# A change to a kernel

A Trainium2 kernel in raw Bass. Each change is traced through the code before it is run; then its result is given, and at the end why.

## The inputs

From the reference program:

~~~python
kernel_name = 'mk_audio_tower_d2_tok_audfeat768_r4_f1310f'
~~~

The reference program's inputs, by name, type and shape:

~~~text
x: float32 [16, 512, 192]
L0_tok_w_qkv: float32 [576, 192]
L0_tok_b_qkv: float32 [576]
L0_tok_w_proj: float32 [192, 192]
L0_tok_b_proj: float32 [192]
L0_attn_qkv_w: float32 [576, 192]
L0_attn_qkv_b: float32 [576]
L0_attn_qkv_B: float32 [576, 192]
L0_attn_proj_w: float32 [192, 192]
L0_attn_proj_b: float32 [192]
L0_attn_proj_B: float32 [192, 192]
L0_ffn_ln1_g: float32 [192]
L0_ffn_ln1_b: float32 [192]
L0_ffn_qkv_w: float32 [192, 576]
L0_ffn_proj_w: float32 [192, 192]
L0_ffn_proj_b: float32 [192]
L0_ffn_ln2_g: float32 [192]
L0_ffn_ln2_b: float32 [192]
L0_ffn_gate_w: float32 [192, 8]
L0_ffn_gate_b: float32 [8]
L0_ffn_w1: float32 [8, 192, 768]
L0_ffn_b1: float32 [8, 768]
L0_ffn_w2: float32 [8, 768, 192]
L0_ffn_b2: float32 [8, 192]
L1_attn_w_qkv: float32 [576, 192]
L1_attn_w_proj: float32 [192, 192]
L1_attn_b_proj: float32 [192]
L1_ffn_w1: float32 [768, 192]
L1_ffn_b1: float32 [768]
L1_ffn_w2: float32 [192, 768]
L1_ffn_b2: float32 [192]
~~~

## The kernel

This version passes the check below. Parts that the changes do not touch are left out, as marked.

~~~python
from contextlib import ExitStack
import numpy as np
import concourse.bass as bass
from concourse import mybir
from concourse.alu_op_type import AluOpType as ALU
ACT = mybir.ActivationFunctionType
F32 = mybir.dt.float32
BF16 = mybir.dt.bfloat16
I32 = mybir.dt.int32
U8 = mybir.dt.uint8
U32 = mybir.dt.uint32
X = mybir.AxisListType.X
P = 128
B = 16
N_IN = 512
C = 192
HEADS = 12
# ... lines 18 to 23 left out
EXPERTS = 8
HIDDEN = 768
HT = HIDDEN // P
T = B * P
TG = 512
NG = T // TG
LN_EPS = 1e-5
SCALE = float(HD) ** -0.5
# ... lines 32 to 34 left out
ROUND = 12582912.0
STREAMS = 2
SHARED = {
# ... lines 38 to 97 left out
def build(nc, x, packed, w1, w2, out):
    with ExitStack() as ctx:
        def sb(name, shape, dt=F32):
            return ctx.enter_context(nc.sbuf_tensor(name, shape, dt))
        sems = {}
        def shared(name):
# ... lines 104 to 106 left out
            part, _, stage = name.partition("_")
            parts = SHARED.get(stage, ())
# ... lines 109 to 114 left out
        def sem(name):
            name = shared(name)[0]
            if name not in sems:
                sems[name] = ctx.enter_context(nc.semaphore(name))
            return sems[name]
        ps = [ctx.enter_context(nc.psum_tensor(f"ps{s}", [P, 4, 512], F32)) for s in range(STREAMS)]
        consts = sb("consts", [P, PACKED])
        def const(name):
            at, rows, cols = OFFSET[name]
            return consts[0:rows, at:at + cols]
        def chunks(name):
            return const(name).rearrange("p (c n) -> p c n", c=2)
        ident = sb("ident", [P, P])
        identb = sb("identb", [P, P], BF16)
# ... lines 129 to 134 stand in the diff
        ARENA = 9984
        FFW_AT = STREAMS * ARENA
        FEAT_AT = FFW_AT + HT * T // 2
        X3_AT = FEAT_AT + 2 * T
        XQ_AT = X3_AT + B * C
        big = sb("big", [P, XQ_AT + T])
        arena = big[:, 0:FFW_AT].rearrange("p (s n) -> p s n", s=STREAMS)
        featT = big[0:HC, FEAT_AT:X3_AT].rearrange("p (c n) -> p c n", c=2)
# ... lines 143 to 167 left out
        def f_take(n, rows=P):
# ... lines 169 to 187 left out
        def tk_take(n, rows=P):
# ... lines 189 to 237 left out
        TILES = 2 * T // P + EXPERTS - 1
        ROW = 2 * C
# ... lines 240 to 242 left out
        EARLY = tuple(range(EXPERTS - 1, 2, -1))
        LATE = (2, 1, 0)
# ... lines 245 to 248 left out
        def e_up(e, k):
            return e_all[:, e, k * HIDDEN:(k + 1) * HIDDEN]
        def e_down(e):
            return e_all[:, e, CHUNKS * HIDDEN:W_ROW].rearrange("p (m z) -> p m z", m=HT)
        def stage_set(at, down_at, up_from):
            parts = [big[:, at + k * HIDDEN:at + (k + 1) * HIDDEN] for k in range(2)] + [up_from]
            return parts, down_at.rearrange("p (m n) -> p m n", m=HT)
        w_stage = [stage_set(XQ_AT, consts[:, HIDDEN:HIDDEN + HT * C], consts[:, 0:HIDDEN]),
                   stage_set(X3_AT, big[:, 4352:4352 + HT * C], big[:, X3_AT + 2 * HIDDEN:X3_AT + 3 * HIDDEN]),
                   stage_set(X3_AT, big[:, X3_AT + 3 * HIDDEN:X3_AT + 3 * HIDDEN + HT * C],
                             big[:, X3_AT + 2 * HIDDEN:X3_AT + 3 * HIDDEN])]
        IN_TOK = 3
        lists_at = XQ_AT + 2 * HIDDEN
        def lists(at, words):
            return big[:, lists_at + at:lists_at + at + words]
# ... lines 264 to 270 stand in the diff
        placed = temp(256, 256).rearrange("p (k b e) -> p k b e", k=2, b=B)
        places = temp(512, 128).rearrange("p (b e) -> p b e", b=B)
        place_f = temp(640, 32).rearrange("p (k b) -> p k b", k=2)
        place_i = temp(672, 32).bitcast(I32).rearrange("p (k b) -> p k b", k=2)
        tile_sums = [temp(704 + 12 * k, 12) for k in range(4)]
        upto = temp(256, TILES * EXPERTS).rearrange("p (i e) -> p i e", i=TILES)
        tile_f = temp(752, TILES)
        tile_e = temp(792, TILES).bitcast(I32)
        b1_parts = temp(832, P)[0:EXPERTS * HT, :].bitcast(BF16).rearrange("p (k n) -> p k n", k=2)
        row_parts = consts[:, 3072:3072 + B * ROW // 2].bitcast(BF16).rearrange("p (b n) -> p b n", b=B)
        e_he = [big[:, k * HIDDEN:(k + 1) * HIDDEN] for k in range(2)]
        e_hi, e_lo = ([big[:, 1536 + part * HIDDEN + k * HIDDEN // 2:1536 + part * HIDDEN + (k + 1) * HIDDEN // 2].bitcast(
            BF16) for k in range(2)] for part in range(2))
        e_x = [big[:, 3072 + 256 * k:3072 + 256 * k + 192].bitcast(BF16) for k in range(2)]
        e_xe = [big[:, 3264 + 256 * k:3264 + 256 * k + 64].bitcast(BF16) for k in range(2)]
# ... lines 286 to 302 stand in the diff
        def stores(k):
            return (TILES - k + 3) // 4
        L1_GROUPS = B // 2
# ... lines 306 to 322 left out
        def l1_take(n, rows=P):
# ... lines 324 to 375 left out
        def _(sp):
            pw_at = {name: OFFSET[name][0] for name in ("tok_pw", "at_pw", "ff_pw")}
            def load_consts(lo, hi, done):
                sp.dma_start(consts[:, lo:hi], packed[:, lo:hi]).then_inc(sem(done), 16)
            def load_spread(name, done):
# ... lines 381 to 385 left out
                sp.dma_start(spread(name)[HD:HD + 1, 0:C], packed[0:1, at + 2 * C:at + 3 * C]).then_inc(sem(done), 16)
            def load_qkv(name, done):
                at = OFFSET[name][0]
                for to, of, n in QKV_ORDER:
                    src = packed[:, at:at + 6 * C].rearrange("p (c n) -> p c n", c=2)[:, :, of:of + n]
                    sp.dma_start(f_weights(name)[:, :, to:to + n], src).then_inc(sem(done), 16)
            load_qkv("tok_w", "tok_consts_loaded")
            load_consts(OFFSET["tok_b"][0], pw_at["tok_pw"], "tok_consts_loaded")
            def load_x(n):
                if n >= 2:
                    sp.wait_ge(sem("tk_piece"), PIECES * (n - 1))
                sp.dma_start(tk_x[n % 2][0:HC], x[n]).then_inc(sem(f"tk_x{n % 2}"), 16)
            load_x(0)
            load_x(1)
            sp.wait_ge(sem("pw_zero"), 3)
            load_spread("tok_pw", "tk_pw")
            load_qkv("at_w", "consts_loaded")
            load_consts(OFFSET["at_b"][0], pw_at["at_pw"], "consts_loaded")
            load_qkv("ff_w", "consts_loaded")
# ... lines 405 to 413 stand in the diff
                sp.dma_start(a[0:HC, :], w1[e, :, 0, :]).then_inc(sem(done), 16)
                sp.dma_start(a[HC:P, :], w1[e, 0:32, 1, :]).then_inc(sem(done), 16)
                sp.dma_start(b[0:64, :], w1[e, 32:HC, 1, :]).then_inc(sem(done), 16)
                sp.dma_start(b[64:P, :], w1[e, 0:64, 0, :]).then_inc(sem(done), 16)
                sp.dma_start(c[0:32, :], w1[e, 64:HC, 0, :]).then_inc(sem(done), 16)
                sp.dma_start(c[32:P, :], w1[e, :, 1, :]).then_inc(sem(done), 16)
                sp.dma_start(down, w2[e]).then_inc(sem(done), 16)
# ... lines 421 to 423 left out
            for n, e in enumerate(EARLY):
                if 0 < n < IN_TOK:
                    sp.wait_ge(sem("w_early"), 7 * n)
                    load_expert(e, 2)
                elif n >= IN_TOK:
                    sp.wait_ge(sem("tk_proj"), B)
                    sp.wait_ge(sem("w_early"), 7 * n)
                    load_expert(e, 0)
            sp.wait_ge(sem("w_early"), 7 * len(EARLY))
            load_expert(LATE[0], 0)
            sp.wait_ge(sem("gate_xturned"), B)
            load_expert(LATE[1], 1)
            sp.wait_ge(sem("b1_parts"), 2)
            sp.dma_start(b1s.rearrange("k m n -> m k n"), b1_parts).then_inc(sem("b1_stored"), 16)
            sp.wait_ge(sem("b1_stored"), 16)
            sp.wait_ge(sem("w_zeros"), EXPERTS)
            for k in range(2):
                sp.dma_start(e_all[64 + 32 * k:65 + 32 * k, :, 4 * HIDDEN:5 * HIDDEN],
# ... lines 442 to 457 stand in the diff
                sp.wait_ge(sem("q_result_" + "dp"[g % 2]), g // 2 + 1)
                for w in range(WINDOWS):
                    sp.dma_start(out.rearrange("b (q w) c -> w q b c", w=WINDOWS)[w][:, 4 * g:4 * g + 4, :],
                                 hs[w * WQ:(w + 1) * WQ, 4 * g:4 * g + 4, :]).then_inc(sem("stored"), 16)
            sp.wait_ge(sem("stored"), 16 * WINDOWS * NG)
        flat_arena = arena[:, :, :].rearrange("p s n -> p (s n)")
        gelu_out = flat_arena[:, 0:HT * T].rearrange("p (m n) -> p m n", m=HT)
# ... lines 465 to 471 stand in the diff
        w1_s = flat_arena[:, q_end:q_end + HT * C].rearrange("p (m n) -> p m n", m=HT)
        w1_q = bf(q_end + HT * C, HT * C // 2).rearrange("p (m n) -> p m n", m=HT)
        q_end2 = q_end + HT * C + HT * C // 2
        csb = flat_arena[0:HC, q_end2:q_end2 + 2 * P].rearrange("p (c n) -> p c n", c=2)
        assert q_end2 + 2 * P <= STREAMS * ARENA
        oq = flat_arena[:, q_end:q_end + B * C].rearrange("p (b n) -> p b n", b=B)
        q_xn = big[:, 0:B * C].rearrange("p (b c) -> p b c", b=B)
# ... lines 479 to 487 left out
        def _(pool):
# ... lines 489 to 492 left out
            nc.gpsimd.memset(ident[:, :], 0.0).then_inc(sem("mask_zero"), 1)
# ... lines 494 to 500 left out
            for r in range(GROUPS):
                nc.gpsimd.affine_select(out=f_pick, in_=f_pick, compare_op=ALU.not_equal, fill=-1.0, base=-32 * r,
                                        pattern=[[-1, 4], [0, P]], channel_multiplier=1).then_inc(sem("f_ready"), 1)
                pool.wait_ge(sem("f_ready"), 9 + r)
            for m in (identb, ident):
                nc.gpsimd.affine_select(out=m[:, :], in_=m[:, :], compare_op=ALU.not_equal, fill=1.0, base=0,
                                        pattern=[[-1, P]], channel_multiplier=1).then_inc(sem("masks_ready"), 1)
            nc.gpsimd.memset(ones[:, :], 1.0).then_inc(sem("masks_ready"), 1)
            nc.gpsimd.iota(iota8[:, :], pattern=[[1, EXPERTS]], base=0, channel_multiplier=0,
                           allow_small_or_imprecise_dtypes=True).then_inc(sem("masks_ready"), 1)
            for k in range(3):
                nc.gpsimd.affine_select(out=pick[:, :, :], in_=pick[:, :, :], compare_op=ALU.not_equal, fill=1.0,
# ... lines 513 to 525 stand in the diff
                k = 2 if n < IN_TOK else 0
                parts, down = w_stage[k]
                if n == IN_TOK:
                    pool.wait_ge(sem("tk_proj"), B)
                pool.wait_ge(sem("w_stage0"), 16 * 7 * (n + 1))
                nc.gpsimd.memset(e_up(e, 4), 0.0).then_inc(sem("w_zeros"), 1)
                for k in range(3):
                    for half in range(2):
                        cols = slice(half * HIDDEN // 2, (half + 1) * HIDDEN // 2)
                        nc.gpsimd.tensor_copy(e_up(e, k)[:, cols], parts[k][:, cols]).then_inc(sem("w_hi"), 1)
                for m in range(0, HT, 2):
                    nc.gpsimd.tensor_copy(e_down(e)[:, m:m + 2, 0:C], down[:, m:m + 2, :]).then_inc(sem("w_hi"), 1)
                pool.wait_ge(sem("w_hi"), 9 * n + 9)
                pool.wait_ge(sem("w_zeros"), n + 1)
                for half in range(2):
                    cols = slice(half * HIDDEN // 2, (half + 1) * HIDDEN // 2)
                    nc.gpsimd.tensor_tensor(e_up(e, 3)[:, cols], parts[0][:, cols], e_up(e, 0)[:, cols],
                                            ALU.subtract).then_inc(sem("w_early"), 1)
                    nc.gpsimd.tensor_tensor(e_up(e, 4)[0:64, cols], parts[1][0:64, cols], e_up(e, 1)[0:64, cols],
                                            ALU.subtract).then_inc(sem("w_early"), 1)
# ... lines 546 to 565 stand in the diff
                if j >= 8:
                    pool.wait_ge(sem(f"m_taken{j % 8}"), 16 * (j // 8))
                nc.gpsimd.indirect_dma_start(
                    out=taken[j], out_offset=None, in_=ys,
                    in_offset=bass.IndirectOffsetOnAxis(ap=place_i[:, j % 2, j // 2:j // 2 + 1], axis=0)).then_inc(
                        sem(f"m_taken{j % 8}"), 16)
            pool.wait_ge(sem("moe_done"), 1)
            nc.gpsimd.memset(big[:, 14336:14336 + B * HEADS * 32], 0.0).then_inc(sem("a_zero"), 1)
            nc.gpsimd.memset(l1_vx[:, :, :, HD:HD + 1].rearrange("p b h o -> p (b h) o"), 1.0).then_inc(sem("a_ones"), 1)
            def kernel_lo(i):
                pool.wait_ge(*after("t_exp", i + 1))
                for k, part in enumerate((kernel32(i), kernel_part(i, 0))):
                    blocks = part.rearrange("p (h n) -> p h n", n=P)
                    nc.gpsimd.affine_select(out=blocks, in_=blocks, compare_op=ALU.not_equal, fill=0.0, base=0,
                                            pattern=[[0, HEADS], [-1, P]],
                                            channel_multiplier=1).then_inc(sem("t_masked"), 1)
                pool.wait_ge(*after("t_masked", 2 * i + 2))
                nc.gpsimd.tensor_tensor(kernel_part(i, 1), kernel32(i), kernel_part(i, 0),
                                        ALU.subtract).then_inc(sem("t_klo"), 1)
# ... lines 585 to 609 left out
        def act_turned_all(act, pre, dst, gain=None, bias=None):
            for t in range(0, B, 2):
                act.wait_ge(sem(f"{pre}_xturned"), t + 2)
                bank = ps[t // 8][0:HC, t % 8 // 2, :].rearrange("p (t c n) -> p c t n", t=2, c=2)
                for c in range(2):
# ... lines 615 to 617 left out
                    else:
                        last = nc.scalar.activation(to, bank[:, c], ACT.Identity, bias=bias[:, c:c + 1],
                                                    scale=gain[:, c:c + 1])
                last.then_inc(sem(f"{pre}_feat"), 1)
        @block.tensor
        def _(pe):
# ... lines 624 to 691 left out
            def tk_pv(u):
# ... lines 693 to 696 left out
                for banks in ((0, 1), (2,)):
                    pe.wait_ge(sem("tk_p"), GROUPS * u + banks[-1] + 1)
                    for w in range(WINDOWS):
                        for k in range(2):
                            for r in banks:
                                for par in range(2):
                                    v = HEADS // 2 * co + 2 * r + par
                                    at = r * TB + (2 * w + k) * P + par * WQ
                                    last = nc.tensor.matmul(
                                        out_tile(v)[:, w * WQ:(w + 1) * WQ], tk_ve[n % 2][:, 2 * w + k, head_at(v), :],
                                        f_pT[u % 2][:, at:at + WQ], start=(k == 0), stop=(k == 1),
                                        skip_group_check=True)
# ... lines 709 to 810 left out
            def f_turned_scores(u):
# ... lines 812 to 816 left out
                for slot in range(4):
# ... lines 818 to 822 left out
                    for r in range(GROUPS):
                        q, k = f_operands(u, 4 * r + slot)
                        last = nc.tensor.matmul(ps[1][:, r, cols], k, q, start=False, stop=True,
                                                skip_group_check=True)
# ... lines 827 to 852 left out
            for u in range(-1, U + 1):
# ... lines 854 to 868 left out
                if u + 1 < U:
                    f_turned_scores(u + 1)
                if piece is not None and ahead:
# ... lines 872 to 878 stand in the diff
                    last = nc.tensor.matmul(ps[0][:, 0, t * EXPERTS:(t + 1) * EXPERTS],
                                            feat32[:, c, t * P:(t + 1) * P], chunks("gate_w")[:, c, :],
                                            start=(c == 0), stop=(c == 1))
            last.then_inc(sem("gate_logits"), 1)
            def turn_back(j):
                for s in range(2):
                    for c in range(2):
                        t = 2 * j + s
                        last = nc.tensor.transpose(turned_back(j)[:, s, c * HC:(c + 1) * HC],
# ... lines 888 to 918 stand in the diff
                last.then_inc(sem("m_turned"), 1)
            def m_up(i, expert):
                pe.wait_ge(sem("m_x"), i + 1)
                x = e_x[i % 2]
                sides = (x[:, 0:P], x[:, P:2 * P], x[:, 2 * P:3 * P], x[:, 0:P], e_xe[i % 2])
                for half, cols in enumerate(M_HALVES):
# ... lines 925 to 940 left out
            def m_down(i, expert):
# ... lines 942 to 944 left out
                for m in range(HT):
# ... lines 946 to 948 left out
                    cols = slice(m * P, (m + 1) * P)
                    for part, n in ((e_hi, 2 * C), (e_lo, C)):
                        last = nc.tensor.matmul(o[:, 0:n], part[i % 2][:, cols], e_at(expert, at, n),
# ... lines 952 to 959 stand in the diff
            m_turn(0)
            m_turn(1)
            experts = {}
            for i in range(-1, TILES + 1):
                if i + 1 < TILES:
                    experts[i + 1] = pe.value_load(tile_e[0:1, i + 1:i + 2], min_val=0, max_val=EXPERTS - 1)
                if 0 <= i and i + 2 < TILES:
# ... lines 967 to 973 left out
            pe.wait_ge(sem("m_y"), TILES)
# ... lines 975 to 994 left out
            def a_product(u):
# ... lines 996 to 999 left out
                for part in range(2):
# ... lines 1001 to 1007 left out
                    last.then_inc(sem("a_" + "qv"[part] + "made"), 1)
# ... lines 1009 to 1215 left out
        def _(act):
# ... lines 1217 to 1231 left out
            def tk_exp(u):
                act.wait_ge(sem("tk_t"), u + 1)
                for r in range(GROUPS):
                    nc.scalar.activation(f_pT[u % 2][:, r * TB:(r + 1) * TB], ps[1][:, r, :], ACT.Exp,
                                         scale=SCALE).then_inc(sem("tk_p"), 1)
# ... lines 1237 to 1290 left out
            def f_take_v(w):
                act.wait_ge(sem("f_vmade"), w + 1)
                nc.scalar.activation(f_ve[w % (V_AHEAD + 1)][:, :, 0:HD], f_v_out(w).rearrange("p (h d) -> p h d", d=HD),
                                     ACT.Copy).then_inc(sem("f_v"), 1)
            def f_max_out(u):
                act.wait_ge(sem("f_mturned"), u + 1)
                nc.scalar.activation(f_mT[u % 2], ps[0][0:HC, 0, 0:P // 2].bitcast(BF16),
                                     ACT.Copy).then_inc(sem("f_mT"), 1)
            def f_exp(u):
                act.wait_ge(sem("f_t"), u + 1)
                for r in range(GROUPS):
                    nc.scalar.activation(f_pT[u % 2][:, r * TB:(r + 1) * TB], ps[1][:, r, :], ACT.Exp,
                                         scale=SCALE).then_inc(sem("f_p"), 1)
# ... lines 1304 to 1331 left out
            def row_hi(j):
                act.wait_ge(sem("m_back"), j + 1)
                nc.scalar.activation(row_parts[:, 2 * j:2 * j + 2, 0:C], turned_back(j), ACT.Copy).then_inc(
                    sem("m_rows_hi"), 1)
            def late_hi(n):
                parts, down = w_stage[n % 2]
                act.wait_ge(sem(f"w_stage{n % 2}"), 16 * 7 * ((len(EARLY) + 1, 1, len(EARLY) + 2)[n]))
# ... lines 1339 to 1355 stand in the diff
                for half, cols in enumerate(M_HALVES):
                    act.wait_ge(sem("m_up"), 2 * i + half + 1)
                    nc.scalar.activation(e_he[i % 2][:, cols], m_hidden(half), ACT.Gelu).then_inc(sem("m_gelu"), 1)
            def m_hi(i):
                if i >= 2:
                    act.wait_ge(sem("m_down"), i - 1)
                for half, cols in enumerate(M_HALVES):
# ... lines 1363 to 1365 left out
                    nc.scalar.activation(e_hi[i % 2][:, cols], m_turned_hidden(half), ACT.Copy).then_inc(sem("m_hi"), 1)
# ... lines 1367 to 1383 left out
            def a_qT_out(t):
                act.wait_ge(*after("a_qturned", t + 1))
                nc.scalar.activation(qT_all[:, :, t * P:(t + 1) * P], ps[1][:, t % 4, 0:GROUPS * P].rearrange(
                    "p (g n) -> p g n", g=GROUPS), ACT.Copy).then_inc(sem("a_qT"), 1)
# ... lines 1388 to 1402 left out
            def uT(g):
                act.wait_ge(*after("t_uturned", g + 1))
                nc.scalar.activation(uT_parts.rearrange("p s n -> p (s n)"),
                                     ps[1][0:4 * HEADS, 2, 0:P].bitcast(BF16), ACT.Copy).then_inc(sem("t_uT"), 1)
# ... lines 1407 to 1449 left out
            for g in range(NG):
                for m in range(HT):
                    k = g * HT + m
                    act.wait_ge(sem("q_up"), k + 1)
                    nc.scalar.activation(gelu_out[:, m, g * TG:(g + 1) * TG], ps[k % 8 // 4][:, k % 4, :],
                                         ACT.Gelu, bias=const("q_b1")[:, m:m + 1],
                                         scale=small[:, 48 + m:49 + m]).then_inc(sem("q_gelu"), 1)
            act.wait_ge(sem("q_hscale"), 1)
            for g in range(1, NG):
                part = gelu_out[:, :, g * TG:(g + 1) * TG]
# ... lines 1460 to 1467 left out
        def _(dve):
# ... lines 1469 to 1483 left out
            def link(ins):
                chain[0] += 1
                ins.then_inc(sem("dve_chain"), 1)
                dve.wait_ge(sem("dve_chain"), chain[0])
# ... lines 1488 to 1541 left out
            def f_take_x(w):
# ... lines 1543 to 1545 left out
                scale = rstd[:, t:t + 1] if w < B else twice_rstd[:, 1, t:t + 1]
# ... lines 1547 to 1605 left out
            def f_x3(t):
                if t == 0:
                    dve.wait_ge(sem("w_early"), 7 * IN_TOK)
                nc.vector.tensor_scalar(x3[:, t, :], hs[:, t, :], meanvar[:, t, 0:1], twice_rstd[:, 0, t:t + 1],
                                        ALU.subtract, ALU.mult).then_inc(sem("f_x3"), 1)
            def f_row_max(u):
                dve.wait_ge(sem("f_s"), u + 1)
                nc.vector.tensor_reduce(f_mx[u % 2].rearrange("p (r n) -> p r n", r=GROUPS)[:, :, 0:4], ps[0][:, 0:3, :].rearrange("p b n -> p (b n)").rearrange(
                    "p (k n) -> p k n", n=P), X, ALU.max).then_inc(sem("f_max"), 1)
# ... lines 1615 to 1617 left out
            def f_residual(u):
# ... lines 1619 to 1626 left out
                if u >= B:
                    nc.vector.tensor_tensor(hs[:, t, :], hs[:, t, :], row, ALU.add).then_inc(sem("ff_sum"), 1)
# ... lines 1629 to 1653 left out
                f_between(u)
            rstd_all("n3")
            def normalize_all(pre, src):
                for t in range(B):
# ... lines 1658 to 1663 stand in the diff
                                        sem("gate_logits_kept"), 1)
            dve.wait_ge(sem("gate_logits_kept"), 1)
            dve.wait_ge(sem("ff_sum"), B)
            for t in range(B):
                ins = nc.vector.max(top8[:, t, :], logits[:, t, :])
            link(ins)
            link(nc.vector.tensor_tensor(gw[:, :, 0:1], top8[:, :, 1:2], top8[:, :, 0:1], ALU.subtract))
            nc.vector.tensor_copy(gw[:, :, 3:4], gw[:, :, 0:1]).then_inc(sem("moe_gap"), 1)
            for t in range(B):
                ins = nc.vector.max_index(idx8[:, t, :], top8[:, t, :], logits[:, t, :])
            link(ins)
            link(nc.vector.tensor_copy(gidx[:, :, :], idx8[:, :, 0:2]))
            for k in range(2):
# ... lines 1677 to 1683 stand in the diff
                                         ALU.add))
            for src, dst, by in ((0, 1, 8), (1, 2, 16), (2, 1, 32)):
                link(nc.vector.tensor_tensor(shifted(ranks[dst], 0), shifted(ranks[src], 0), shifted(ranks[src], by),
# ... lines 1687 to 1689 left out
            def row_lo(j):
                dve.wait_ge(sem("m_rows_hi"), j + 1)
                nc.vector.tensor_tensor(row_parts[:, 2 * j:2 * j + 2, C:ROW], turned_back(j),
                                        row_parts[:, 2 * j:2 * j + 2, 0:C], ALU.subtract).then_inc(sem("m_rows"), 1)
# ... lines 1694 to 1701 left out
            link(nc.vector.tensor_scalar(sums(0), ps[0][:, 0, 2 * P:2 * P + EXPERTS], 1.0 / P, 0.494, ALU.mult, ALU.add))
            link(nc.vector.tensor_scalar(sums(0), sums(0), ROUND, ROUND, ALU.add, ALU.subtract))
            for k in range(3):
                link(nc.vector.tensor_tensor(sums(k + 1), sums(k), sums(k, 1 << k), ALU.add))
            link(nc.vector.scalar_tensor_tensor(out=places, in0=sums(3, 1).unsqueeze(1).to_broadcast([P, B, EXPERTS]),
                                                scalar=float(P), in1=ps[0][:, 0, P:2 * P].rearrange("p (b e) -> p b e", b=B),
                                                op0=ALU.mult, op1=ALU.add))
# ... lines 1709 to 1714 stand in the diff
                                         iota_tiles.unsqueeze(2).to_broadcast([P, TILES, EXPERTS]), ALU.is_le))
# ... lines 1716 to 1727 stand in the diff
            link(nc.vector.tensor_tensor(gw[:, :, 1:2], gw[:, :, 1:2], gw[:, :, 2:3], ALU.mult))
            nc.vector.tensor_tensor(cw[:, :, :], chosen[:, 0], gw[:, :, 2:3].to_broadcast([P, B, EXPERTS]), ALU.mult)
# ... lines 1730 to 1753 stand in the diff
                if i >= 2:
# ... lines 1755 to 1761 stand in the diff
                for half, cols in enumerate((slice(0, 4 * P), slice(4 * P, HIDDEN))):
                    dve.wait_ge(*after("m_hi", 2 * i + half + 1))
                    nc.vector.tensor_tensor(e_lo[i % 2][:, cols], m_turned_hidden(half), e_hi[i % 2][:, cols],
                                            ALU.subtract).then_inc(sem("m_lo"), 1)
# ... lines 1766 to 1849 left out
            def rescale(g, it):
                s, x, rest, parts = l1_s[g % 4], scale_of(g, 0), scale_of(g, 1), x_parts[g % 4]
# ... lines 1852 to 2038 left out
            for g in range(NG):
                part = gelu_out[:, :, g * TG:(g + 1) * TG]
# ... lines 2041 to 2072 left out
def kernel(**inputs):
# ... lines 2074 to 2080 left out
    parts = {
# ... lines 2082 to 2110 left out
~~~

## The check

Each version is built for the chip and then run in the instruction-level simulator with its race detector on. The run must end, and the outputs must be finite and agree with the reference within bounds. A version can fail by a data race, a semaphore race, a deadlock, NaN or inf, wrong values, a read of memory that it has not written, or a refusal by the build. The simulator fills memory that was never written with NaN and refuses most reads of bytes that still belong to an earlier tile.

## Change 1, to the kernel above

~~~diff
--- before.py
+++ after.py
@@ -129,6 +129,8 @@
         ones = sb("ones", [P, P])
         pick = sb("pick", [4 * HEADS, HEADS, P], BF16)
         iota8 = sb("iota8", [P, EXPERTS])
+        iota_row = sb("iota_row", [P, P])
+        iota_p = sb("iota_p", [P, 1])
         hs = sb("hs", [P, B, C])
         logits = sb("logits", [P, B, EXPERTS])
         cw = sb("cw", [P, B, EXPERTS])
@@ -264,7 +266,7 @@
         below = lists(0, P // 2).bitcast(BF16)
         ones_b = lists(64, P // 2).bitcast(BF16)
         ranks = [lists(128 + 96 * k, 96).bitcast(BF16) for k in range(3)]
-        iota_tiles = lists(416, TILES)
+        iota_tiles = iota_row[:, 0:TILES]
         def temp(at, words):
             return consts[:, 1920 + at:1920 + at + words]
         chosen = temp(0, 256).rearrange("p (k b e) -> p k b e", k=2, b=B)
@@ -286,17 +288,28 @@
         e_row = [big[:, 3584 + 192 * k:3584 + 192 * (k + 1)].bitcast(BF16) for k in range(4)]
         e_y = [big[:, 32512 + C * k:32512 + C * (k + 1)] for k in range(4)]
         taken = [big[:, W_AT + C * k:W_AT + C * (k + 1)] for k in range(2 * B)]
-        xs = nc.dram_tensor("rows_dram", (TILES * P, ROW), BF16, kind="Internal").ap()
+        xs = nc.dram_tensor("rows_dram", (T, ROW), BF16, kind="Internal").ap()
         ys = nc.dram_tensor("results_dram", (TILES * P, C), F32, kind="Internal").ap()
         b1s = nc.dram_tensor("bias_dram", (2, EXPERTS * HT, P), BF16, kind="Internal").ap()
-        zero_row = big[:, 34560:34560 + ROW // 2].bitcast(BF16)
+        CHOICES = 2 * B
+        HOT = 8
+        slot_hot = big[:, X3_AT:X3_AT + CHOICES * P // 2].bitcast(BF16).rearrange("p (j n) -> p j n", j=CHOICES)
+        hot_words = CHOICES * TILES // 2
+        tile_hot_p = big[:, 4352:4352 + hot_words].bitcast(BF16).rearrange("p (j i) -> p j i", j=CHOICES)
+        tile_hot_t = big[:, X3_AT + 2048:X3_AT + 2048 + hot_words].bitcast(BF16).rearrange("p (j i) -> p j i", j=CHOICES)
+        place_tile, place_slot = temp(960, CHOICES), temp(992, CHOICES)
+        token_f, token_i = temp(1024, TILES), temp(1064, TILES).bitcast(I32)
+        FIRST_BIASED = 8
         M_HALVES = (slice(0, 4 * P), slice(4 * P, HIDDEN))
         def m_hidden(half):
             return ps[0][:, half, 0:(4 - 2 * half) * P]
         def m_x_out(i):
             return ps[0][:, 2 + i % 2, 0:ROW // 2].bitcast(BF16)
+        def m_bias_out(i):
+            return ps[0][:, 2 + i % 2, C:2 * C]
         def m_turned_hidden(half):
             return ps[1][:, half, 0:(4 - 2 * half) * P]
+        token_sums = ps[0][:, 0, 2 * P + 16:2 * P + 16 + 2 * TILES]
         def turned_back(j):
             bank = 1 + j % 7
             return ps[bank // 4][:, bank % 4, 0:2 * C].rearrange("p (s c) -> p s c", s=2)
@@ -405,9 +418,6 @@
             load_consts(OFFSET["ln1_g"][0], PACKED, "consts_loaded")
             load_spread("at_pw", "f_pw")
             load_spread("ff_pw", "f_pw")
-            sp.wait_ge(sem("m_zero"), 1)
-            sp.dma_start(xs.rearrange("(i p) n -> p i n", p=P),
-                         zero_row.unsqueeze(1).to_broadcast([P, TILES, ROW])).then_inc(sem("m_cleared"), 16)
             def load_expert(e, k):
                 (a, b, c), down = w_stage[k]
                 done = f"w_stage{k % 2}"
@@ -442,16 +452,11 @@
                              b1s[k:k + 1].rearrange("k (e m) n -> k e (m n)", e=EXPERTS)).then_inc(sem("b1_rows"), 16)
             sp.wait_ge(sem("w_late"), 1)
             load_expert(LATE[2], 0)
-            def load_rows(i):
-                if i >= 4:
-                    sp.wait_ge(sem("m_turned"), i - 3)
-                sp.dma_start(e_row[i % 4], xs[i * P:(i + 1) * P, :]).then_inc(sem(f"m_row{i % 4}"), 16)
-            sp.wait_ge(sem("m_sent"), 16 * 2 * B)
-            for i in range(4):
-                load_rows(i)
+            for j in range(B // 2):
+                sp.wait_ge(sem("m_rows"), j + 1)
+                sp.dma_start(xs.rearrange("(b p) n -> p b n", p=P)[:, 2 * j:2 * j + 2, :],
+                             row_parts[:, 2 * j:2 * j + 2, :]).then_inc(sem("m_kept"), 16)
             for i in range(TILES):
-                if i + 4 < TILES:
-                    load_rows(i + 4)
                 sp.wait_ge(sem("m_y"), i + 1)
                 sp.dma_start(ys[i * P:(i + 1) * P, :], e_y[i % 4]).then_inc(sem(f"m_stored{i % 4}"), 16)
             for g in range(NG):
@@ -465,7 +470,7 @@
         def bf(lo, words):
             return flat_arena[:, lo:lo + words].bitcast(BF16)
         feat32 = flat_arena[0:HC, 0:2 * T].rearrange("p (c n) -> p c n", c=2)
-        cwT = flat_arena[0:EXPERTS, 0:T]
+        cwT = big[0:EXPERTS, X3_AT:X3_AT + T]
         q_at = HT * T
         wq1T = bf(q_at, HT * P)[0:HC, :].rearrange("p (c n) -> p c n", c=2)
         q_end = q_at + HT * P + HT * C // 2
@@ -513,13 +518,14 @@
                                         base=-k, pattern=[[-4, HEADS], [0, P]],
                                         channel_multiplier=1).then_inc(sem("pick_ready"), 1)
                 pool.wait_ge(sem("pick_ready"), k + 1)
-            nc.gpsimd.memset(zero_row, 0.0).then_inc(sem("m_zero"), 1)
             nc.gpsimd.memset(ones_b, 1.0).then_inc(sem("m_lists"), 1)
             nc.gpsimd.memset(below, 1.0).then_inc(sem("m_lists"), 1)
             nc.gpsimd.memset(lists(128, 288), 0.0).then_inc(sem("m_lists"), 1)
-            nc.gpsimd.iota(iota_tiles, pattern=[[1, TILES]], base=0, channel_multiplier=0,
+            nc.gpsimd.iota(iota_row[:, :], pattern=[[1, P]], base=0, channel_multiplier=0,
                            allow_small_or_imprecise_dtypes=True).then_inc(sem("m_lists"), 1)
-            pool.wait_ge(sem("m_lists"), 4)
+            nc.gpsimd.iota(iota_p[:, :], pattern=[[0, 1]], base=0, channel_multiplier=1,
+                           allow_small_or_imprecise_dtypes=True).then_inc(sem("m_lists"), 1)
+            pool.wait_ge(sem("m_lists"), 5)
             nc.gpsimd.affine_select(out=below, in_=below, compare_op=ALU.is_gt, fill=0.0, base=0, pattern=[[1, P]],
                                     channel_multiplier=-1).then_inc(sem("m_lists"), 1)
             def split_expert(n, e):
@@ -546,20 +552,20 @@
                 for m in range(0, HT, 2):
                     nc.gpsimd.tensor_tensor(e_down(e)[:, m:m + 2, C:2 * C], down[:, m:m + 2, :],
                                             e_down(e)[:, m:m + 2, 0:C], ALU.subtract).then_inc(sem("w_early"), 1)
-            pool.wait_ge(sem("m_cleared"), 16)
             for n, e in enumerate(EARLY):
                 split_expert(n, e)
             pool.wait_ge(sem("f_out"), U)
             for e in LATE:
                 nc.gpsimd.memset(e_up(e, 4), 0.0).then_inc(sem("w_zeros"), 1)
-            pool.wait_ge(sem("m_places"), 1)
-            for t in range(B):
-                if t % 2 == 0:
-                    pool.wait_ge(sem("m_rows"), t // 2 + 1)
-                for k in range(2):
-                    nc.gpsimd.indirect_dma_start(
-                        out=xs, out_offset=bass.IndirectOffsetOnAxis(ap=place_i[:, k, t:t + 1], axis=0),
-                        in_=row_parts[:, t, :], in_offset=None).then_inc(sem("m_sent"), 16)
+            pool.wait_ge(sem("m_kept"), 16 * (B // 2))
+            pool.wait_ge(sem("m_tokens"), 1)
+            for i in range(TILES):
+                if i >= 4:
+                    pool.wait_ge(sem("m_turned"), i - 3)
+                nc.gpsimd.indirect_dma_start(
+                    out=e_row[i % 4], out_offset=None, in_=xs,
+                    in_offset=bass.IndirectOffsetOnAxis(ap=token_i[:, i:i + 1], axis=0)).then_inc(
+                        sem(f"m_row{i % 4}"), 16)
             for k in range(4):
                 pool.wait_ge(sem(f"m_stored{k}"), 16 * stores(k))
             for j in range(2 * B):
@@ -872,7 +878,7 @@
                     f_v_product(u + V_AHEAD)
             pe_turn_all(pe, "gate")
             pe.wait_ge(sem("gate_feat"), B // 2)
-            nc.tensor.transpose(ps[0][0:EXPERTS * HT, 0, 3 * P:4 * P], const("b1"), ident[:, :]).then_inc(
+            nc.tensor.transpose(ps[1][0:EXPERTS * HT, 3, 0:P], const("b1"), ident[:, :]).then_inc(
                 sem("b1_turned"), 1)
             for t in range(B):
                 for c in range(2):
@@ -888,31 +894,38 @@
                                                    feat32[:, c, t * P:(t + 1) * P], ident[0:HC, 0:HC])
                 last.then_inc(sem("m_back"), 1)
             for j in range(7):
+                if j == 6:
+                    pe.wait_ge(sem("b1_parts"), 2)
                 turn_back(j)
             pe.wait_ge(sem("m_ranks"), 1)
-            pe.wait_ge(sem("m_lists"), 5)
+            pe.wait_ge(sem("m_lists"), 6)
             nc.tensor.matmul(ps[0][:, 0, P:2 * P], below, ranks[0][:, 64:192], start=True, stop=False)
             nc.tensor.matmul(ps[0][:, 0, P:2 * P], ones_b, ranks[2][:, 56:184], start=False, stop=True)
             nc.tensor.matmul(ps[0][:, 0, 2 * P:2 * P + EXPERTS], ones_b, ranks[2][:, 184:192], start=True,
                              stop=True).then_inc(sem("m_ranked"), 1)
             pe.wait_ge(sem("m_rows"), 1)
             turn_back(7)
+            pe.wait_ge(sem("m_hot_p"), 1)
+            for j in range(CHOICES):
+                if j % HOT == 0:
+                    pe.wait_ge(sem("m_slot_hot"), j // HOT + 2)
+                for part, hot in enumerate((tile_hot_t, tile_hot_p)):
+                    last = nc.tensor.matmul(token_sums[:, part * TILES:(part + 1) * TILES], slot_hot[:, j, :], hot[:, j, :],
+                                            start=(j == 0), stop=(j == CHOICES - 1), skip_group_check=True)
+            last.then_inc(sem("m_found"), 1)
             pe.wait_ge(sem("moe_cw"), 1)
             pe.wait_ge(sem("m_rows"), 8)
             for t in range(B):
                 last = nc.tensor.transpose(ps[1][0:EXPERTS, t // 4, (t % 4) * P:(t % 4 + 1) * P], cw[:, t, :],
                                            ident[:, :])
             last.then_inc(sem("moe_cwturned"), 1)
-            pe.wait_ge(sem("moe_cwT"), 1)
-            for t in range(B):
-                last = nc.tensor.matmul(ps[t // 8][:, t % 8 // 2, (t % 2) * C:(t % 2 + 1) * C],
-                                        cwT[:, t * P:(t + 1) * P], const("b2"), start=True, stop=True)
-                if t % 8 == 7:
-                    last.then_inc(sem("moe_bias2"), 1)
             def m_turn(i):
                 pe.wait_ge(sem(f"m_row{i % 4}"), 16 * (i // 4 + 1))
                 if i >= 2:
                     pe.wait_ge(sem("m_x"), i - 1)
+                t = i - FIRST_BIASED
+                if 0 <= t < B:
+                    nc.tensor.matmul(m_bias_out(i), cwT[:, t * P:(t + 1) * P], const("b2"), start=True, stop=True)
                 for c in range(3):
                     last = nc.tensor.transpose(m_x_out(i)[:, c * P:(c + 1) * P], e_row[i % 4][:, c * P:(c + 1) * P],
                                                identb[:, :])
@@ -952,8 +965,9 @@
                                                 start=(m == 0 and part is e_hi), stop=(m == HT - 1),
                                                 skip_group_check=True)
                 last.then_inc(sem("m_down"), 1)
-            pe.wait_ge(sem("moe_b2_added"), 2)
+            pe.wait_ge(sem("moe_cwT"), 1)
             pe.wait_ge(sem("m_tiles"), 1)
+            pe.wait_ge(sem("m_tokens"), 1)
             pe.wait_ge(sem("w_early"), 7 * len(EARLY))
             pe.wait_ge(sem("w_late"), len(LATE))
             pe.wait_ge(sem("b1_rows"), 32)
@@ -1339,17 +1353,20 @@
                 for k in range(3):
                     nc.scalar.activation(e_up(LATE[n], k), parts[k], ACT.Copy)
                 nc.scalar.activation(e_down(LATE[n])[:, :, 0:C], down, ACT.Copy).then_inc(sem("w_late_hi"), 1)
+            late_hi(0)
+            late_hi(1)
             for j in range(7):
                 row_hi(j)
             act.wait_ge(sem("moe_gap"), 1)
             nc.scalar.activation(gw[:, :, 1:2], gw[:, :, 3:4], ACT.Exp).then_inc(sem("moe_gapexp"), 1)
+            late_hi(2)
             row_hi(7)
-            late_hi(0)
+            act.wait_ge(sem("m_tile_hot"), 1)
+            act.wait_ge(sem("m_lists"), 6)
+            nc.scalar.activation(tile_hot_p, tile_hot_t, ACT.Copy, scale=iota_p[:, 0:1]).then_inc(sem("m_hot_p"), 1)
             act.wait_ge(sem("moe_cwturned"), 1)
             nc.scalar.activation(cwT, ps[1][0:EXPERTS, :, :].rearrange("p b n -> p (b n)"),
                                  ACT.Copy).then_inc(sem("moe_cwT"), 1)
-            late_hi(1)
-            late_hi(2)
             def m_gelu(i):
                 if i >= 2:
                     act.wait_ge(*after("m_hturned", 2 * (i - 1)))
@@ -1658,6 +1675,23 @@
                     nc.vector.tensor_scalar(x3[:, t, :], src[:, t, :], meanvar[:, t, 0:1], rstd[:, t:t + 1],
                                             ALU.subtract, ALU.mult).then_inc(sem(f"{pre}_xn"), 1)
             normalize_all("gate", x3)
+            def late_lo(n):
+                parts, down = w_stage[n % 2]
+                e = LATE[n]
+                dve.wait_ge(sem("w_late_hi"), n + 1)
+                dve.wait_ge(sem("w_zeros"), len(EARLY) + n + 1)
+                nc.vector.tensor_tensor(e_up(e, 3), parts[0], e_up(e, 0), ALU.subtract)
+                nc.vector.tensor_tensor(e_up(e, 4)[0:64, :], parts[1][0:64, :], e_up(e, 1)[0:64, :], ALU.subtract)
+                nc.vector.tensor_tensor(e_down(e)[:, :, C:2 * C], down, e_down(e)[:, :, 0:C], ALU.subtract).then_inc(
+                    sem("w_late"), 1)
+            dve.wait_ge(sem("b1_turned"), 1)
+            b1_rows = ps[1][0:EXPERTS * HT, 3, 0:P]
+            nc.vector.tensor_copy(b1_parts[:, 0, :], b1_rows).then_inc(sem("b1_parts"), 1)
+            dve.wait_ge(sem("b1_parts"), 1)
+            nc.vector.tensor_tensor(b1_parts[:, 1, :], b1_rows, b1_parts[:, 0, :], ALU.subtract).then_inc(
+                sem("b1_parts"), 1)
+            late_lo(0)
+            late_lo(1)
             dve.wait_ge(sem("gate_logits"), 1)
             nc.vector.tensor_tensor(logits[:, :, :], ps[0][:, 0, 0:B * EXPERTS].rearrange("p (b e) -> p b e", b=B),
                                     const("gate_b").unsqueeze(1).to_broadcast([P, B, EXPERTS]), ALU.add).then_inc(
@@ -1677,7 +1711,7 @@
                 ins = nc.vector.tensor_tensor(chosen[:, k], iota8[:, :].unsqueeze(1).to_broadcast([P, B, EXPERTS]),
                                               gidx[:, :, k:k + 1].to_broadcast([P, B, EXPERTS]), ALU.is_equal)
             link(ins)
-            dve.wait_ge(sem("m_lists"), 5)
+            dve.wait_ge(sem("m_lists"), 6)
             def shifted(v, by):
                 return v[:, 64 - by:192 - by]
             link(nc.vector.tensor_tensor(shifted(ranks[0], 0).rearrange("p (b e) -> p b e", b=B), chosen[:, 0], chosen[:, 1],
@@ -1709,6 +1743,26 @@
             link(nc.vector.tensor_tensor(placed, chosen, places.unsqueeze(1).to_broadcast([P, 2, B, EXPERTS]), ALU.mult))
             link(nc.vector.tensor_reduce(place_f, placed, X, ALU.add))
             nc.vector.tensor_copy(place_i, place_f).then_inc(sem("m_places"), 1)
+            flat_place = place_f.rearrange("p k b -> p (k b)")
+            link(nc.vector.tensor_scalar(place_tile, flat_place, 1.0 / P, -63.5 / P, ALU.mult, ALU.add))
+            link(nc.vector.tensor_scalar(place_tile, place_tile, ROUND, ROUND, ALU.add, ALU.subtract))
+            link(nc.vector.scalar_tensor_tensor(out=place_slot, in0=place_tile, scalar=-float(P), in1=flat_place,
+                                                op0=ALU.mult, op1=ALU.add))
+            nc.vector.tensor_tensor(tile_hot_t, iota_tiles.unsqueeze(1).to_broadcast([P, CHOICES, TILES]),
+                                    place_tile.unsqueeze(2).to_broadcast([P, CHOICES, TILES]), ALU.is_equal).then_inc(
+                                        sem("m_tile_hot"), 1)
+            for j in range(0, CHOICES, HOT):
+                nc.vector.tensor_tensor(slot_hot[:, j:j + HOT, :], iota_row[:, :].unsqueeze(1).to_broadcast([P, HOT, P]),
+                                        place_slot[:, j:j + HOT].unsqueeze(2).to_broadcast([P, HOT, P]),
+                                        ALU.is_equal).then_inc(sem("m_slot_hot"), 1)
+                if j == 0:
+                    dve.wait_ge(sem("m_hot_p"), 1)
+                    for k in range(2):
+                        last = nc.vector.scalar_tensor_tensor(
+                            out=tile_hot_t[:, k * B:(k + 1) * B, :], in0=tile_hot_t[:, k * B:(k + 1) * B, :],
+                            scalar=float(P), in1=iota_row[:, 0:B].unsqueeze(2).to_broadcast([P, B, TILES]),
+                            op0=ALU.mult, op1=ALU.mult)
+                    last.then_inc(sem("m_slot_hot"), 1)
             for j in range(4, 8):
                 row_lo(j)
             link(nc.vector.tensor_tensor(upto, sums(3).unsqueeze(1).to_broadcast([P, TILES, EXPERTS]),
@@ -1716,12 +1770,6 @@
             link(nc.vector.tensor_reduce(tile_f, upto, X, ALU.add))
             link(nc.vector.tensor_scalar(tile_f, tile_f, float(EXPERTS - 1), None, ALU.min))
             nc.vector.tensor_copy(tile_e, tile_f).then_inc(sem("m_tiles"), 1)
-            dve.wait_ge(sem("b1_turned"), 1)
-            b1_rows = ps[0][0:EXPERTS * HT, 0, 3 * P:4 * P]
-            nc.vector.tensor_copy(b1_parts[:, 0, :], b1_rows).then_inc(sem("b1_parts"), 1)
-            dve.wait_ge(sem("b1_parts"), 1)
-            nc.vector.tensor_tensor(b1_parts[:, 1, :], b1_rows, b1_parts[:, 0, :], ALU.subtract).then_inc(
-                sem("b1_parts"), 1)
             dve.wait_ge(sem("moe_gapexp"), 1)
             link(nc.vector.tensor_scalar(gw[:, :, 2:3], gw[:, :, 1:2], 1.0, None, ALU.add))
             link(nc.vector.reciprocal(gw[:, :, 2:3], gw[:, :, 2:3]))
@@ -1730,24 +1778,11 @@
             link(nc.vector.tensor_tensor(logits[:, :, :], chosen[:, 1], gw[:, :, 1:2].to_broadcast([P, B, EXPERTS]),
                                          ALU.mult))
             nc.vector.tensor_tensor(cw[:, :, :], cw[:, :, :], logits[:, :, :], ALU.add).then_inc(sem("moe_cw"), 1)
-            def late_lo(n):
-                parts, down = w_stage[n % 2]
-                e = LATE[n]
-                dve.wait_ge(sem("w_late_hi"), n + 1)
-                dve.wait_ge(sem("w_zeros"), len(EARLY) + n + 1)
-                nc.vector.tensor_tensor(e_up(e, 3), parts[0], e_up(e, 0), ALU.subtract)
-                nc.vector.tensor_tensor(e_up(e, 4)[0:64, :], parts[1][0:64, :], e_up(e, 1)[0:64, :], ALU.subtract)
-                nc.vector.tensor_tensor(e_down(e)[:, :, C:2 * C], down, e_down(e)[:, :, 0:C], ALU.subtract).then_inc(
-                    sem("w_late"), 1)
-            late_lo(0)
-            for half in range(2):
-                dve.wait_ge(sem("moe_bias2"), half + 1)
-                rows = hs[:, half * 8:(half + 1) * 8, :].rearrange("p (b t) c -> p b (t c)", t=2)
-                nc.vector.tensor_tensor(rows, rows, ps[half][:, :, 0:2 * C], ALU.add).then_inc(
-                    sem("moe_b2_added"), 1)
+            dve.wait_ge(sem("m_found"), 1)
+            link(nc.vector.tensor_reduce(token_f, token_sums.rearrange("p (k i) -> p i k", k=2), X, ALU.add))
+            nc.vector.tensor_copy(token_i, token_f).then_inc(sem("m_tokens"), 1)
             for k in range(2):
                 nc.vector.memset(e_xe[k][64:P, :], 1.0)
-            late_lo(1)
             late_lo(2)
             def m_x(i):
                 dve.wait_ge(sem("m_turned"), i + 1)
@@ -1755,7 +1790,11 @@
                     dve.wait_ge(sem("m_up"), 2 * (i - 1))
                 rows = m_x_out(i)
                 nc.vector.tensor_copy(e_x[i % 2], rows)
-                nc.vector.tensor_copy(e_xe[i % 2][0:64, :], rows[0:64, P:2 * P]).then_inc(sem("m_x"), 1)
+                last = nc.vector.tensor_copy(e_xe[i % 2][0:64, :], rows[0:64, P:2 * P])
+                t = i - FIRST_BIASED
+                if 0 <= t < B:
+                    last = nc.vector.tensor_tensor(hs[:, t, :], hs[:, t, :], m_bias_out(i), ALU.add)
+                last.then_inc(sem("m_x"), 1)
             def m_lo(i):
                 if i >= 2:
                     dve.wait_ge(sem("m_down"), i - 1)
~~~

### Trace

1. Hunks in order.
- New SBUF tensors `iota_row` [128,128] and `iota_p` [128,1], 516 bytes per partition in all. `iota_tiles` becomes a view of `iota_row`.
- `xs` shrinks to T=2048 rows. New views are `slot_hot`, `tile_hot_p`, `tile_hot_t`, `place_tile`, `place_slot`, `token_f`, `token_i`, `m_bias_out` and `token_sums`. `zero_row` goes.
- SP drops the clearing DMA and the row loads, and stores `row_parts` to `xs` on `m_kept`.
- `cwT` moves to X3_AT. `m_lists` rises from 5 to 6 increments.
- Pool drops the scatter and gathers rows by `token_i` into `e_row`.
- PE: the b1 transpose moves to ps[1] bank 3. `turn_back(6)` gets a wait. 64 token matmuls are added. The bias matmuls move into `m_turn`.
- ACT: `late_hi` moves earlier, and a scaled copy makes `tile_hot_p`.
- DVE: `late_lo(0)`, `late_lo(1)` and the b1 split move earlier. Hot matrices and tokens are added. The bias add moves into `m_x`.

2. Addresses. FFW_AT=19968, FEAT_AT=26112, X3_AT=30208, XQ_AT=33280, and `big` has 35328 words. TILES=32+7=39.
- `slot_hot` is 2048 words, 30208..32256. `tile_hot_t` is 624 words, 32256..32880. `tile_hot_p` is 4352..4976. `cwT` is 30208..32256 on 8 partitions.
- The new temps are consts 2880..3023, above `b1_parts` (2752..2880) and below `row_parts` (3072). The printed load order puts tok, at and ff blocks first, each with at least 1152 weight words and a 3C=576-word pw part. These columns therefore fall among spent attention weights, ahead of the small constants. OFFSET itself is left out.

3. Does `slot_hot` or `tile_hot_t` overwrite expert stage 1 (X3_AT..+2304, and 4352..5504)? Its readers are `late_hi(1)` on ACT and `late_lo(1)` on DVE. `late_lo(1)` waits `w_late_hi` ≥ 2 and stands before the hot writes on DVE, where further linked operations lie between. ACT writes `tile_hot_p` after `m_tile_hot`, a DVE increment later than `late_lo(1)`. Both regions are free by then.

4. The moved b1. `pe_turn_all` had filled bank 7, and PE waits `gate_feat` ≥ 8 before the transpose, so ACT has read it. `turned_back(6)` has bank 1+6=7, and the printed `pe.wait_ge(sem("b1_parts"), 2)` at j=6 holds it. DVE needs only `b1_turned` to produce those two increments. The writes land in consts 2752..2880 before the gate matmuls have read `gate_w`; by step 2 that region is spent weights, and the PE's FF reads precede `b1_turned`.

5. Could the moved late experts form a cycle?
- `late_hi(0)` needs w_stage0=672: five early loads and LATE[0], gated by `w_early`=35 from Pool, whose `m_cleared` wait is gone together with its producer.
- `late_hi(1)` needs the load after `gate_xturned`=16.
- `late_lo(0)` needs `w_zeros`=6, given by Pool after `f_out`.
- `late_hi(2)` needs w_stage0=784. SP reaches that load after `b1_parts`=2, `w_zeros`=8 and `w_late`=1, and none needs `row_hi(7)`. SP's new `m_rows` waits come after the load. No cycle appears.

6. DVE, ACT and PE around the hot matrices. PE `turn_back(7)` needs `m_rows`=1. The loop `for j in range(4, 8)` implies that row_lo 0..3 come earlier; their lines are left out. ACT then runs `row_hi(7)`, waits `m_tile_hot`, and gives `m_hot_p`. DVE waits that only after publishing `m_tile_hot` and the first slot group. `m_slot_hot` goes 1 (slots 0..7), 2 (scaled t), 3, 4, 5. PE waits j//8+2 = 2, 3, 4, 5. DVE's in-place scaling starts after `m_hot_p`, so ACT has read the unscaled bytes and the write they depend on has completed.

7. Are the two token groups legal in one bank? Both use columns of ps[0] bank 0, 272..311 and 311..350, and both have `start=(j == 0)`. The Trainium skill's PSUM page says that a second `first_mm` clears the first group's bits over the whole bank, and the next matmul without it overwrites. So part 0 loses its j=0 term: at j=1 its columns have clear bits and are replaced. This looks like a wrong-value fault.

8. What was lost? Part 0 multiplies `tile_hot_t`, scaled by `scalar=float(P)` and `iota_row[:, 0:B]`. Choice j=k*16+b carries 128*b. For j=0, b=0, so the whole `tile_hot_t[:, 0, :]` is zero and the discarded product is zero. Part 1 starts last; none of its terms is lost. At j=1 both groups are open without start: part 0 overwrites zero with its true value and sets bits, and part 1 accumulates. j=2..31 accumulate in both. The suspicion yields no numerical error.

9. Exactness and indices. 128*b ≤ 1920 and p ≤ 127 are exact in bf16. Place 0 gives -0.496, rounding to zero; 127 gives 0.496, to 0; 128 gives 0.504, to 1. Slots are place minus 128*tile. Each used (slot, tile) receives one choice, so token = 128*b+p, matching `"(b p) n -> p b n"`. An empty slot gives 0, a valid finite row whose result is never taken. The reduce over k adds both parts. `m_lists` is 3+2=5, then 6, and PE, ACT and DVE each wait 6.

10. Bank 0 between engines: DVE reads sums and places before `m_tile_hot`, and the token matmuls follow `m_hot_p`. DVE reads `token_sums` after `m_found`, and `m_up` follows `m_tokens`. `cwT` overlaps `slot_hot`, but the cw transposes follow the token matmuls on PE. The tensor-engine page has matmuls completing in program order, so `moe_cwturned` covers those reads.

11. Gather. Pool waits `m_kept`=8*16=128, every store, and `m_tokens`. `e_row` covers 3584..4352, inside old `feat32`; the last `turn_back` finished before `m_rows`=8, which the last store needed. Gather 4 waits `m_turned` ≥ 1, and gather 38 waits ≥ 35, the turn of tile 34 in the same slot. `m_row{k}` thus never has two DMAs in flight. `m_places` is no longer waited, yet `m_tokens` comes from a later DVE instruction with linked waits between, so it covers `place_i`.

12. Bias. At i=8 PE writes words 192..384 of bank 2; the bf16 rows use 0..192. Transposes may clear bits but not those data. `m_turn(10)` waits `m_x` ≥ 9, whose increment now sits on the bias add. The last bias is i=23 (t=15), below 39. `cwT` ends at 32256, below `e_y` at 32512; `tile_hot_t` overlaps `e_y`, but is last read before `m_found`. The DVE add has one PSUM input, legal. `b2` is read later than before, while the new temps stay in spent columns. Removing `moe_b2_added` also removes the ps bank use it guarded; `moe_cwT` frees ps[1].

13. ACT `Copy` with a [P,1] `scale` is a per-partition operand, which the scalar-engine page lists for every ACTIVATE. The 516 added bytes cannot be totalled from printed lines.

14. Weighing: the riskiest new access is the doubly started bank 0 pair, closed by the `iota_row[:, 0:B]` factor being zero at j=0. Remaining doubt lies in hidden offsets and the shared semaphore map. The forecast is that the version passes.

Verdict before the run: it passes the check (chance of passing: 83 in 100).

### Result

The version passed the check. It also gave the right result on a Trainium2 chip.

## Why change 1 passed

A near version failed with a data race:

~~~text
PsumBankConflict: PSUM bank conflict (core 0): DVE READ(ps0) and the earlier PE WRITE(ps0) both use PSUM bank 0, partitions 0-31, and nothing orders them: the earlier instruction is PE instruction #3915 and engine DVE is only synchronized with PE instructions through #3905.
Prior Instruction I-5816 :  PE Matmult out=[dt.float32@ps0_set+32:[[2048, 128], [1, 8]]] in=[dt.float32@consts_set+6352:[[11222, 96], [1, 8]], dt.float32@big_set+2560:[[35328, 96], [1, 128]]] start_tensor_calc=False stop_tensor_calc=True tile_size=(128, 128) tile_position=(0, 0) 
[cut]
~~~

From that version to this one:

~~~diff
--- before.py
+++ after.py
@@ -879,5 +879,5 @@
             pe_turn_all(pe, "gate")
             pe.wait_ge(sem("gate_feat"), B // 2)
-            nc.tensor.transpose(ps[0][0:EXPERTS * HT, 0, 3 * P:4 * P], const("b1"), ident[:, :]).then_inc(
+            nc.tensor.transpose(ps[1][0:EXPERTS * HT, 3, 0:P], const("b1"), ident[:, :]).then_inc(
                 sem("b1_turned"), 1)
             for t in range(B):
@@ -895,4 +895,6 @@
                 last.then_inc(sem("m_back"), 1)
             for j in range(7):
+                if j == 6:
+                    pe.wait_ge(sem("b1_parts"), 2)
                 turn_back(j)
             pe.wait_ge(sem("m_ranks"), 1)
@@ -1684,5 +1686,5 @@
                     sem("w_late"), 1)
             dve.wait_ge(sem("b1_turned"), 1)
-            b1_rows = ps[0][0:EXPERTS * HT, 0, 3 * P:4 * P]
+            b1_rows = ps[1][0:EXPERTS * HT, 3, 0:P]
             nc.vector.tensor_copy(b1_parts[:, 0, :], b1_rows).then_inc(sem("b1_parts"), 1)
             dve.wait_ge(sem("b1_parts"), 1)
~~~

The skill's PSUM page forbids two engines in one bank and quadrant at once, even at disjoint columns. The change moves DVE's b1 split ahead of `dve.wait_ge(sem("gate_logits"), 1)`, so its only PE wait is `b1_turned`. PE goes straight on to the gate matmuls in `ps[0]` bank 0.

In the near version `b1_rows` was also in bank 0. The message shows the collision. The PE write at `ps0_set+32` is 8 columns wide, hence t=4. The `big_set+2560` operand is 2048+512, hence c=1. That is the tenth gate matmul. DVE is synchronized through #3905, and ten later is #3915, so #3905 is likely the b1 transpose. The DVE read is likely the first `b1_rows` copy, as the message names no instruction for it.

Here `nc.tensor.transpose(ps[1][0:EXPERTS * HT, 3, 0:P]` and the matching `b1_rows` use bank 7, which the gate matmuls do not touch. ACT has emptied that bank by `gate_feat` = 8. Its next PE writer is `turn_back(6)` (1+6=7), held by `pe.wait_ge(sem("b1_parts"), 2)` until both DVE reads finish. In the kernel before the change, the split stood after the `gate_logits` wait, which covered those matmuls.

The trace in hindsight. The forecast was right. Step 4 decided it for bank 7: `gate_feat` before the transpose, `b1_parts` before `turn_back(6)`. It never says why bank 0 would fail, and step 10's list of bank 0 accesses omits the gate matmuls beside the early split.

Step 11 is false in "`e_row` covers 3584..4352, inside old `feat32`": `feat32` is 2*T = 4096 words, so 4096..4352 lies beyond it.

Step 8 correctly resolves step 7: the dropped product has factor b=0. Step 2 rested on the left-out `OFFSET`; the message puts the gate matmul's consts operand at 6352, above 3023. Step 6 inferred row_lo 0..3 from left-out lines. The pass settles the unsummed SBUF space of step 13 and, for the simulator, the hidden offsets and shared semaphore names.

To carry over. When a PSUM reader is moved ahead of a wait on a later PE group, check which matmuls PE issues right after the reader's remaining wait, and whether they share its bank. If the result moves to another bank, check the wait before that bank's next writer.
